# A change to a kernel

A Trainium2 kernel in raw Bass. Each change is traced through the code before it is run; then its result is given, and at the end why.

## The inputs

From the reference program:

~~~python
kernel_name = 'mk_adaln_ffn_d1_seqx_r4_2dda2a'
~~~

The reference program's inputs, by name, type and shape:

~~~text
x: float32 [32, 64, 1024]
itok_B_0_7: int32 [32]
L0_cond_W: float32 [1024, 1024]
L0_cond_Wr: float32 [8, 1024]
L0_cond_A: float32 [8, 16, 1024]
L0_cond_B: float32 [8, 1024, 16]
L0_ffn_lora_A: float32 [8, 16, 1024]
L0_ffn_lora_B: float32 [8, 1024, 16]
L0_ffn_W: float32 [1024, 1024]
L0_ffn_bias: float32 [1024]
L0_ffn_lora_weights: float32 [8]
~~~

## The kernel

This version passes the check below. Parts that the changes do not touch are left out, as marked.

~~~python
import concourse.bass as bass
from concourse import mybir
from contextlib import ExitStack
ROWS, D = 2048, 1024
P = 128
KD = D // P
KH = KD // 2
E, R = 8, 16
ER = E * R
HALF = 512
NH = D // HALF
SEQ = 64
HR = ER + E
SUBS = 2
PAIRS = ROWS // (SUBS * P)
LANG_BIAS = 5.0
SCALING = 2.0
BELOW = -3.0e38
RAW = 4
WARM_UP = 11
KB = 1024
PIECES = [("F00", 0), ("W0", 1), ("F01", 2), ("F02", 3), ("F03", 0), ("W1", 1), ("W2", 2),
          ("F10", 3), ("F11", 0), ("F12", 1), ("F13", 2),
          ("W3", 0), ("W4", 1), ("W5", 0), ("W6", 1), ("W7", 0), ("W8", 1)]
W_ROWS = [0, 4, 1, 5, 2, 6, 3, 8, 7]
W_SLOT = [0, 1, 2, 0, 1, 0, 1, 0, 1]
FT_BANK = [4, 5, 6, 7, 1, 2, 3, 4, 5, 6, 7, 1, 4, 5, 6, 7]
BLOCKS = [(0, 0), (1, 0), (2, 0), (0, 1), (1, 1), (2, 1), (3, 0), (3, 1), (4, 0), (4, 1), (5, 0), (5, 1),
          (6, 0), (6, 1), (7, 0), (8, 0), (8, 1), (7, 1)]
M_BANK = [0, 2, 1, 3, 4, 5] + [n % 6 for n in range(6, len(BLOCKS))]
B11, B21, B22, BF = "B11", "B21", "B22", "BF"
B12 = "B12"
def what_block(n):
    j, h = BLOCKS[n]
    d = W_ROWS[j]
    if d == KD:
        return BF, h
    return (((B11, B12), (B21, B22))[d // KH][h], d % KH)
ACT_READS = {B11: ("hi", "raw"), B21: ("hi", "raw"), B12: ("raw",), B22: ("hi",), BF: ("hi",)}
DVE_READS = {B11: ("lo",), B21: ("lo",), B12: ("t1",), B22: ("lo", "t3"), BF: ("lo",)}
ACT_AFTER, DVE_AFTER = {}, {}
# ... lines 42 to 46 left out
def act_reads_to(n):
    return ACT_AFTER[what_block(n), ACT_READS[what_block(n)[0]][-1]]
def dve_reads_to(n):
    return DVE_AFTER[what_block(n), DVE_READS[what_block(n)[0]][-1]]
T_ORDER = ("T1", "T3", "T2", "T4")
def t_done(name, p):
    return len(T_ORDER) * p + T_ORDER.index(name) + 1
A_KINDS = ("A11", "A12", "A21", "A22")
SPLIT_KINDS = ("A11", "A12", "A22")
S_KINDS = ("S1", "S2", "S3", "S4")
PRODUCTS = ("P1", "P2", "P3", "P4", "P5", "P6", "P7")
LEFT = {"P1": "A11", "P2": "A12", "P3": "S4", "P4": "A22", "P5": "S1", "P6": "S2", "P7": "S3"}
RIGHT = {"P1": B11, "P2": B21, "P3": B22, "P4": "T4", "P5": "T1", "P6": "T2", "P7": "T3"}
def adaln_ffn(nc, xt, xn, ids, w_blocks, wr, a, lora_a, lora_b, ffn_w, bias, lora_weights, out):
    f32, f32r, i32 = mybir.dt.float32, mybir.dt.float32r, mybir.dt.int32
    ALU = mybir.AluOpType
    ACT = mybir.ActivationFunctionType
    AX = mybir.AxisListType
    slot_of, loaded = {}, {}
    fills = [0] * RAW
    for name, slot in PIECES:
        fills[slot] += 1
        slot_of[name], loaded[name] = slot, 16 * fills[slot]
    ctx = ExitStack()
    with ctx:
        def sb(name, shape, dt=f32):
            return ctx.enter_context(nc.sbuf_tensor(name, shape, dt))
        def sem(name):
            return ctx.enter_context(nc.semaphore(name))
        ident = sb("ident", [P, P])
# ... lines 77 to 98 left out
        arena = sb("arena", [P, 201 * KB // 4])
        def at(name, kb, shape, dt=f32):
            return nc.alloc_sbuf_tensor_at(name, shape, dt, offset=base + int(kb * KB))
        T_AT = [12, 40, 68, 96]
        D_AT = [0, 28, 56, 84]
        direct = [at(f"direct{p}", D_AT[p], [P, 2, 3, HALF], f32r) for p in range(KH)]
        diff = [at(f"diff{p}", T_AT[p], [P, 2, 4, HALF], f32r) for p in range(KH)]
        f_hi = [at(f"f{h}_hi", 96 + 32 * h, [P, KD, HALF], f32r) for h in range(NH)]
        f_lo = [at(f"f{h}_lo", 112 + 32 * h, [P, KD, HALF], f32r) for h in range(NH)]
# ... lines 108 to 116 left out
        X_AT = {"A22b": 160, "S2": 164, "A11": 168, "A12": 172, "A22a": 180,
                "S1": 144, "S3": 148, "S4": 152}
        x_op = {k: at(f"x_{k}", kb, [P, 2, KH, P], f32r) for k, kb in X_AT.items()}
        raw = [at(f"raw{s}", 184 + 4 * s, [P, 1024]) for s in range(RAW)]
        x_raw = {k: at(f"raw_{k}", 184 + 2 * i, [P, HALF]) for i, k in enumerate(A_KINDS)}
        bf = at("bf", 192, [P, NH, 2, HALF], f32r)
        m_raw = [at(f"m_raw{p}", kb, [P, 4, HALF]) for p, kb in enumerate((68, 76, 176))]
        m_raw.append(m_raw[2])
        M_SLOT = {"T2": 0, B11: 0, "T4": 1, B21: 1, "T3": 2, B12: 2, "T1": 3}
        lora = at("lora", 56, [P, 4, HALF])
        af_hi, af_lo = at("af_hi", 40, [P, D], f32r), at("af_lo", 44, [P, D], f32r)
        bf_hi, bf_lo = at("bf_hi", 48, [P, D], f32r), at("bf_lo", 52, [P, D], f32r)
        AF_STAGE, BF_STAGE = [0, 2], [1, 3]
        halves = [slice(h * HALF, (h + 1) * HALF) for h in range(NH)]
        s_raw = {k: at(f"raw_{k}", kb, [P, HALF]) for k, kb in (("S1", 176), ("S2", 178), ("S3", 124.5), ("S4", 116.5))}
        def op_of(kind, q):
            return x_op[f"A22{'ab'[q % 2]}" if kind == "A22" else kind]
        ps = ctx.enter_context(nc.psum_tensor("ps", [P, 8, 512], f32))
        H_BANK, T_BANK = [6, 7], 7
        A_BANK, B_BANK, C_BANK = 0, 1, 2
        raw_loaded = [sem(f"raw_loaded{s}") for s in range(RAW)]
# ... lines 138 to 140 left out
        ids_loaded, bias_loaded = sem("ids_loaded"), sem("bias_loaded")
        x_loaded = {k: sem(f"x_loaded_{k}") for k in A_KINDS}
        nat_loaded = [sem(f"nat_loaded{b}") for b in range(2)]
        stored = [sem(f"stored{b}") for b in range(2)]
        af_hi_done, af_lo_done = sem("af_hi_done"), sem("af_lo_done")
        bf_hi_done, bf_lo_done = sem("bf_hi_done"), sem("bf_lo_done")
        ft_product, ft_added, ft_hi_done = sem("ft_product"), sem("ft_added"), sem("ft_hi_done")
        ft0_even_lo, ft0_odd_lo, ft1_lo = sem("ft0_even_lo"), sem("ft0_odd_lo"), sem("ft1_lo")
        w_hi_done, w_lo_done, w_front_lo = sem("w_hi_done"), sem("w_lo_done"), sem("w_front_lo")
        m_product, m_act_read, m_dve_read = sem("m_product"), sem("m_act_read"), sem("m_dve_read")
        t2_raw, t4_raw = sem("t2_raw"), sem("t4_raw")
        t_hi_done, t_lo_done = sem("t_hi_done"), sem("t_lo_done")
        ident_zero, ident_ready = sem("ident_zero"), sem("ident_ready")
        rank_ready, ids_ready, lang_hit, lang_ready = (sem(n) for n in ("rank_ready", "ids_ready", "lang_hit",
                                                                        "lang_ready"))
        x_hi_done = {k: sem(f"x_hi_{k}") for k in SPLIT_KINDS + S_KINDS}
        x_lo_done = {k: sem(f"x_lo_{k}") for k in SPLIT_KINDS + S_KINDS}
        s_summed = {k: sem(f"summed_{k}") for k in S_KINDS}
        product_done = {k: sem(f"done_{k}") for k in PRODUCTS}
        rank11, rank21, rank22, rank12 = (sem(f"rank{n}") for n in (11, 21, 22, 12))
# ... lines 161 to 177 left out
        def _(sp):
            dram = {f"W{n}": w_blocks[d] for n, d in enumerate(W_ROWS)}
            dram |= {f"F{h}{q}": ffn_w[h, q] for h in range(NH) for q in range(KD // 2)}
            def load_low_rank(h):
                sp.dma_start(lora[:, AF_STAGE[h], :], lora_a[:, halves[h]]).then_inc(af_loaded[h], 16)
                sp.dma_start(lora[:, BF_STAGE[h], :], lora_b[:, halves[h]]).then_inc(bf_loaded[h], 16)
                if h == 0:
                    sp.dma_start(coef[:, :], lora_weights.rearrange("(e a) -> e a", a=1)
                                 .unsqueeze(1).to_broadcast([E, R, 1])).then_inc(coef_loaded, 16)
            ended = {"F03": [(ft0_even_lo, 1), (ft0_odd_lo, 1)], "W1": [(w_lo_done, 1), (w_front_lo, 1)],
                     "W2": [(ft0_even_lo, 2), (ft0_odd_lo, 2)], "F10": [(ft0_even_lo, 3), (ft0_odd_lo, 3)],
                     "F11": [(ft0_even_lo, 4), (ft0_odd_lo, 4)], "F12": [(w_lo_done, 2), (w_front_lo, 2)],
                     "F13": [(w_lo_done, 3)], "W3": [(ft1_lo, 4)], "W4": [(ft1_lo, 6)],
                     "W5": [(w_lo_done, 4)], "W6": [(w_lo_done, 5)], "W7": [(w_lo_done, 6)], "W8": [(w_lo_done, 7)]}
            load_low_rank(0)
            for name, slot in PIECES:
                for s, count in ended.get(name, []):
                    sp.wait_ge(s, count)
                sp.dma_start(raw[slot][:, :], dram[name]).then_inc(raw_loaded[slot], 16)
                if name == "F00":
                    load_low_rank(1)
# ... lines 199 to 202 left out
            def load_x(kind, q):
                sp.dma_start(x_raw[kind][:, :], xt[4 * q + A_KINDS.index(kind)]).then_inc(x_loaded[kind], 16)
            def load_nat(q):
                for s in range(SUBS):
                    sp.dma_start(x_nat[:, q % 2, s, :], xn[SUBS * q + s]).then_inc(nat_loaded[q % 2], 16)
            def store(q, n, made):
                s, h = n // 10 - 1, n % 10 - 1
                sp.wait_ge(c_done[n], made)
                sp.dma_start(out[SUBS * q + s, :, halves[h]], x_nat[:, q % 2, s, halves[h]]).then_inc(stored[q % 2], 16)
            sp.wait_ge(w_lo_done, 8)
            load_x("A11", 0)
            load_x("A12", 0)
            sp.wait_ge(w_lo_done, 9)
            load_x("A21", 0)
            load_x("A22", 0)
# ... lines 218 to 251 left out
            for b in range(2):
                sp.wait_ge(stored[b], 64 * PAIRS // 2)
        @block.scalar
        def _(act):
            def hi_af(h):
                act.wait_ge(af_loaded[h], 16)
                nc.scalar.activation(af_hi[:, halves[h]], lora[:, AF_STAGE[h], :], ACT.Copy).then_inc(af_hi_done, 1)
            def hi_bf(h):
                act.wait_ge(coef_loaded, 16)
                act.wait_ge(bf_loaded[h], 16)
                nc.scalar.activation(bf_hi[:, halves[h]], lora[:, BF_STAGE[h], :], ACT.Copy, scale=coef[:, 0:1])\
                  .then_inc(bf_hi_done, 1)
            def hi_ft(h, *chunks):
                for c in chunks:
                    act.wait_ge(ft_added, KD * h + c + 1)
                    nc.scalar.activation(f_hi[h][:, c, :], raw[slot_of[f"F{h}{c // 2}"]][:, halves[c % 2]],
                                         ACT.Copy).then_inc(ft_hi_done, 1)
            def hi_w(n):
                slot = slot_of[f"W{n}"]
                act.wait_ge(raw_loaded[slot], loaded[f"W{n}"])
                if n >= 3:
                    act.wait_ge(m_product, {3: 4, 4: 5, 5: 8, 6: 10, 7: 12, 8: 14}[n])
                nc.scalar.activation(w_hi[W_SLOT[n]][:, :, :].rearrange("p c n -> p (c n)"), raw[slot][:, :],
                                     ACT.Copy).then_inc(w_hi_done, 1)
            def read_block(n):
                kind, p = what_block(n)
                src = ps[:, M_BANK[n], :]
                act.wait_ge(m_product, n + 1)
                for what in ACT_READS[kind]:
                    if what == "raw":
                        if p == 3:
                            act.wait_ge(t_lo_done, t_done({B11: "T2", B21: "T4", B12: "T3"}[kind], 2))
                        dst = m_raw[p][:, M_SLOT[kind], :]
                    elif kind == BF:
                        dst = bf[:, p, 0, :]
                    else:
                        dst = direct[p][:, 0, (B11, B21, B22).index(kind), :]
                    nc.scalar.activation(dst, src, ACT.Copy).then_inc(m_act_read, 1)
            def hi_t(p, *names):
                for name in names:
                    if p == 2:
                        act.wait_ge(t_lo_done, t_done("T4", 1))
                    if p == 3:
                        act.wait_ge(m_product, 16)
                    if name in ("T1", "T3"):
                        act.wait_ge(m_dve_read, DVE_AFTER[(B12, p), "t1"] if name == "T1" else DVE_AFTER[(B22, p), "t3"])
                    else:
                        act.wait_ge(t2_raw if name == "T2" else t4_raw, p + 1)
                    nc.scalar.activation(diff[p][:, 0, T_ORDER.index(name), :], m_raw[p][:, M_SLOT[name], :],
                                         ACT.Copy).then_inc(t_hi_done, 1)
            def hi_x(kind, q):
                if kind in A_KINDS:
                    act.wait_ge(x_loaded[kind], 16 * (q + 1))
                else:
                    act.wait_ge(s_summed[kind], q + 1)
                user = next(k for k in PRODUCTS if LEFT[k] == kind)
                back = 2 if kind == "A22" else 1
                if q >= back:
                    act.wait_ge(product_done[user], q - back + 1)
                nc.scalar.activation(op_of(kind, q)[:, 0, :, :].rearrange("p c n -> p (c n)"),
                                     (x_raw | s_raw)[kind][:, :], ACT.Copy).then_inc(x_hi_done[kind], 1)
            def set_banks(q):
                b, c = (ps[:, 3 * (q % 2) + n, :] for n in (B_BANK, C_BANK))
                if q < 2:
                    act.wait_ge(m_dve_read, dve_reads_to(12 + 3 * q + B_BANK))
                else:
                    act.wait_ge(c_done[21], q - 1)
                if q == 1:
                    act.wait_ge(bf_diff_made, 1)
                act.wait_ge(bias_ready, 1)
                nc.scalar.activation(b, bias_row[:, halves[0]], ACT.Copy).then_inc(b_set, 1)
                if q < 2:
                    act.wait_ge(m_dve_read, dve_reads_to(12 + 3 * q + C_BANK))
                else:
                    act.wait_ge(c_done[12], q - 1)
                nc.scalar.activation(c, bias_row[:, halves[1]], ACT.Copy).then_inc(c_set, 1)
            hi_af(0)
            hi_bf(0)
            hi_af(1)
            hi_ft(0, 0, 1)
            hi_bf(1)
            hi_w(0)
            hi_ft(0, 2, 3, 4, 5, 6, 7)
            hi_w(1)
            hi_w(2)
            read_block(0)
            hi_ft(1, 0, 1, 2, 3)
            read_block(1)
            hi_ft(1, 4, 5, 6, 7)
            read_block(2)
            read_block(3)
            hi_w(3)
            hi_t(0, "T1")
            read_block(4)
# ... lines 346 to 368 left out
            read_block(16)
            act.wait_ge(m_product, 17)
            hi_x("A11", 0)
            hi_x("A12", 0)
            hi_t(3, "T3", "T2", "T4")
            act.wait_ge(t_lo_done, t_done("T4", 3))
            hi_x("A22", 0)
            read_block(17)
# ... lines 377 to 379 left out
            def exp_of_gap(q):
                act.wait_ge(gap_ready, q + 1)
                nc.scalar.activation(expo[:, :], gap[:, :], ACT.Exp).then_inc(expo_ready, 1)
            def hi_g(q):
                act.wait_ge(g_turned, q + 1)
                if q >= 1:
                    act.wait_ge(rank21, q)
                nc.scalar.activation(g_hi[:, :], ps[:, T_BANK, 0:SUBS * P], ACT.Copy).then_inc(g_hi_done, 1)
            for q in range(PAIRS):
                hi_x("S4", q)
                if q == 0:
# ... lines 391 to 395 left out
                    set_banks(1)
                    act.wait_ge(bf_diff_made, 2)
                    nc.scalar.activation(bf_diff[:, 0, :], bf_diff_raw[:, :], ACT.Copy).then_inc(bf_diff_hi_done, 1)
                    hi_x("S2", 1)
                    hi_x("S1", 1)
# ... lines 401 to 413 left out
                    hi_x("S3", q + 1)
        @block.gpsimd
        def _(pool):
            def lo(dst, src, hi, hi_ready, count, done):
                pool.wait_ge(hi_ready, count)
                nc.gpsimd.tensor_tensor(dst, src, hi.bitcast(f32), ALU.subtract).then_inc(done, 1)
            def lo_ft(h, c, done):
                lo(f_lo[h][:, c, :], raw[slot_of[f"F{h}{c // 2}"]][:, halves[c % 2]], f_hi[h][:, c, :],
                   ft_hi_done, KD * h + c + 1, done)
            def lo_w(n, start=0):
                lo(w_lo[W_SLOT[n]][:, start:, :].rearrange("p c n -> p (c n)"), raw[slot_of[f"W{n}"]][:, start * P:],
                   w_hi[W_SLOT[n]][:, start:, :].rearrange("p c n -> p (c n)"), w_hi_done, n + 1, w_lo_done)
            nc.gpsimd.memset(ident[:, :], 0.0).then_inc(ident_zero, 1)
            pool.wait_ge(ident_zero, 1)
            nc.gpsimd.affine_select(out=ident[:, :], in_=ident[:, :], compare_op=ALU.not_equal, fill=1.0,
                                    base=0, pattern=[[-1, P]], channel_multiplier=1).then_inc(ident_ready, 1)
            lo_ft(0, 0, ft0_even_lo)
            lo_w(0, start=KH)
            for c in (2, 4, 6):
                lo_ft(0, c, ft0_even_lo)
            lo_w(1, start=KH)
            lo_w(2)
            for c in range(KD):
                lo_ft(1, c, ft1_lo)
            lo_w(3)
            for n in range(4, KD + 1):
                lo_w(n)
        @block.vector
        def _(dve):
            mult, add, sub, eq = ALU.mult, ALU.add, ALU.subtract, ALU.is_equal
            def lo_af(h):
                dve.wait_ge(af_hi_done, h + 1)
                nc.vector.tensor_tensor(af_lo[:, halves[h]], lora[:, AF_STAGE[h], :],
                                        af_hi[:, halves[h]].bitcast(f32), sub).then_inc(af_lo_done, 1)
            def lo_bf(h):
                dve.wait_ge(bf_hi_done, h + 1)
                nc.vector.scalar_tensor_tensor(out=bf_lo[:, halves[h]], in0=lora[:, BF_STAGE[h], :],
                                               scalar=coef[:, 0:1], in1=bf_hi[:, halves[h]].bitcast(f32),
                                               op0=mult, op1=sub).then_inc(bf_lo_done, 1)
            def add_ft(h, *chunks):
                for c in chunks:
                    piece = f"F{h}{c // 2}"
                    half = raw[slot_of[piece]][:, halves[c % 2]]
                    dve.wait_ge(raw_loaded[slot_of[piece]], loaded[piece])
                    dve.wait_ge(ft_product, KD * h + c + 1)
                    nc.vector.scalar_tensor_tensor(out=half, in0=ps[:, FT_BANK[KD * h + c], :], scalar=SCALING,
                                                   in1=half, op0=mult, op1=add).then_inc(ft_added, 1)
            def lo_ft0(c):
                dve.wait_ge(ft_hi_done, c + 1)
                nc.vector.tensor_tensor(f_lo[0][:, c, :], raw[slot_of[f"F0{c // 2}"]][:, halves[c % 2]],
                                        f_hi[0][:, c, :].bitcast(f32), sub).then_inc(ft0_odd_lo, 1)
            def lo_w_front(n):
                dve.wait_ge(w_hi_done, n + 1)
                nc.vector.tensor_tensor(w_lo[W_SLOT[n]][:, 0:KH, :].rearrange("p c n -> p (c n)"),
                                        raw[slot_of[f"W{n}"]][:, 0:KH * P],
                                        w_hi[W_SLOT[n]][:, 0:KH, :].rearrange("p c n -> p (c n)").bitcast(f32),
                                        sub).then_inc(w_front_lo, 1)
            def read_block(n):
                kind, p = what_block(n)
                src = ps[:, M_BANK[n], :]
                for what in DVE_READS[kind]:
                    if what == "lo":
                        dve.wait_ge(m_act_read, act_reads_to(n))
                        if kind == BF:
                            hi, dst = bf[:, p, 0, :], bf[:, p, 1, :]
                        else:
                            hi, dst = (direct[p][:, i, (B11, B21, B22).index(kind), :] for i in range(2))
                        nc.vector.tensor_tensor(dst, src, hi.bitcast(f32), sub).then_inc(m_dve_read, 1)
                    elif what == "t1":
                        dve.wait_ge(m_act_read, ACT_AFTER[(B12, p), "raw"])
                        if p == 3:
                            dve.wait_ge(t_lo_done, t_done("T1", 2))
                        nc.vector.tensor_tensor(m_raw[p][:, M_SLOT["T1"], :], src, m_raw[p][:, M_SLOT[B11], :], sub)\
                          .then_inc(m_dve_read, 1)
                    else:
                        b12 = m_raw[p][:, M_SLOT[B12], :]
                        nc.vector.tensor_tensor(b12, src, b12, sub).then_inc(m_dve_read, 1)
            def lo_t(p, *names):
                for name in names:
                    i = T_ORDER.index(name)
                    dve.wait_ge(t_hi_done, t_done(name, p))
                    nc.vector.tensor_tensor(diff[p][:, 1, i, :], m_raw[p][:, M_SLOT[name], :],
                                            diff[p][:, 0, i, :].bitcast(f32), sub).then_inc(t_lo_done, 1)
            def t2(p):
                dve.wait_ge(m_dve_read, DVE_AFTER[(B22, p), "t3"])
                dve.wait_ge(m_act_read, ACT_AFTER[(B11, p), "raw"])
                b11, t3 = m_raw[p][:, M_SLOT[B11], :], m_raw[p][:, M_SLOT["T3"], :]
                nc.vector.tensor_tensor(b11, t3, b11, add).then_inc(t2_raw, 1)
            def t4(p):
                dve.wait_ge(t2_raw, p + 1)
                dve.wait_ge(m_act_read, ACT_AFTER[(B21, p), "raw"])
                b21 = m_raw[p][:, M_SLOT[B21], :]
                nc.vector.tensor_tensor(b21, b21, m_raw[p][:, M_SLOT["T2"], :], sub).then_inc(t4_raw, 1)
            def s3(q):
                dve.wait_ge(x_loaded["A11"], 16 * (q + 1))
                dve.wait_ge(x_loaded["A21"], 16 * (q + 1))
                if q >= 1:
                    dve.wait_ge(x_lo_done["S3"], q)
                nc.vector.tensor_tensor(s_raw["S3"][:, :], x_raw["A11"][:, :], x_raw["A21"][:, :], sub)\
                  .then_inc(s_summed["S3"], 1)
            def s1(q):
                dve.wait_ge(x_loaded["A22"], 16 * (q + 1))
                if q >= 1:
                    dve.wait_ge(x_lo_done["S1"], q)
                nc.vector.tensor_tensor(s_raw["S1"][:, :], x_raw["A21"][:, :], x_raw["A22"][:, :], add)\
                  .then_inc(s_summed["S1"], 1)
            def s2(q):
                dve.wait_ge(s_summed["S1"], q + 1)
                if q >= 1:
                    dve.wait_ge(x_lo_done["S2"], q)
                nc.vector.tensor_tensor(s_raw["S2"][:, :], s_raw["S1"][:, :], x_raw["A11"][:, :], sub)\
                  .then_inc(s_summed["S2"], 1)
            def s4(q):
                dve.wait_ge(x_loaded["A12"], 16 * (q + 1))
                dve.wait_ge(s_summed["S2"], q + 1)
                if q >= 1:
                    dve.wait_ge(x_lo_done["S4"], q)
                nc.vector.tensor_tensor(s_raw["S4"][:, :], x_raw["A12"][:, :], s_raw["S2"][:, :], sub)\
                  .then_inc(s_summed["S4"], 1)
            def lo_x(kind, q):
                dve.wait_ge(x_hi_done[kind], q + 1)
                hi, dst = (op_of(kind, q)[:, i, :, :].rearrange("p c n -> p (c n)") for i in range(2))
                nc.vector.tensor_tensor(dst, (x_raw | s_raw)[kind][:, :], hi.bitcast(f32), sub)\
                  .then_inc(x_lo_done[kind], 1)
            lo_af(0)
            lo_bf(0)
            add_ft(0, 0, 1)
            lo_af(1)
            lo_ft0(1)
            lo_bf(1)
            add_ft(0, 2, 3)
            lo_w_front(0)
            add_ft(0, 4)
            lo_ft0(3)
            add_ft(0, 5, 6)
            lo_ft0(5)
            add_ft(0, 7)
            lo_ft0(7)
            lo_w_front(1)
            read_block(0)
            add_ft(1, 0, 1, 2, 3)
            read_block(1)
            add_ft(1, 4, 5, 6, 7)
            read_block(2)
            for e in range(E):
                ins = nc.vector.memset(rank[:, :, e:e + 1], float(E - e))
            ins.then_inc(rank_ready, 1)
            dve.wait_ge(ids_loaded, 16 * P // SEQ)
            nc.vector.tensor_scalar(ids_rank[:, :], ids_raw[:, :], -1.0, float(E), mult, add).then_inc(ids_ready, 1)
            dve.wait_ge(rank_ready, 1)
            dve.wait_ge(ids_ready, 1)
# ... lines 565 to 567 left out
            dve.wait_ge(lang_hit, 1)
            nc.vector.tensor_scalar(lang[:, :, :], lang[:, :, :], LANG_BIAS, None, mult).then_inc(lang_ready, 1)
            read_block(3)
            lo_t(0, "T1")
# ... lines 572 to 611 left out
            def spread(v):
                return v.unsqueeze(2).to_broadcast([P, SUBS, E])
# ... lines 614 to 627 left out
            def choose_two(q):
                for s in range(SUBS):
                    dve.wait_ge(h_product[s], q + 1)
                nc.vector.tensor_tensor(logits[:, :, :], ps[:, H_BANK[0]:H_BANK[0] + SUBS, ER:HR],
                                        lang[:, SUBS * q:SUBS * (q + 1), :], add).then_inc(logits_ready, 1)
                dve.wait_ge(logits_ready, q + 1)
                choose(q, 0, logits)
                nc.vector.scalar_tensor_tensor(out=rest[:, :, :], in0=first[:, :, :], scalar=BELOW,
                                               in1=logits[:, :, :], op0=mult, op1=add).then_inc(rest_ready, 1)
                dve.wait_ge(rest_ready, q + 1)
                choose(q, 1, rest)
                nc.vector.tensor_tensor(gap[:, :], top[:, 1, :], top[:, 0, :], sub).then_inc(gap_ready, 1)
            def gate(q):
                dve.wait_ge(expo_ready, q + 1)
# ... lines 642 to 666 left out
            def add_bank(q, n, bank, done):
                quarter = x_nat[:, q % 2, n // 10 - 1, halves[n % 10 - 1]]
                nc.vector.tensor_tensor(quarter, ps[:, 3 * (q % 2) + bank, :], quarter, add).then_inc(done, 1)
            def add_p1(q):
                dve.wait_ge(nat_loaded[q % 2], 32 * (q // 2 + 1))
                dve.wait_ge(product_done["P1"], q + 1)
                add_bank(q, 11, B_BANK, with_p1)
            def add_p6(q):
                dve.wait_ge(product_done["P6"], q + 1)
                add_bank(q, 12, B_BANK, with_p6)
            def add_p5(q):
                dve.wait_ge(product_done["P5"], q + 1)
                add_bank(q, 22, C_BANK, with_p5)
            def lo_g(q):
                dve.wait_ge(g_hi_done, q + 1)
                nc.vector.tensor_tensor(g_lo[:, :], ps[:, T_BANK, 0:SUBS * P], g_hi[:, :].bitcast(f32), sub)\
                  .then_inc(g_lo_done, 1)
# ... lines 684 to 743 left out
                add_bank(q, 21, B_BANK, c_done[21])
        @block.tensor
        def _(pe):
            def ft(h, *chunks):
                for c in chunks:
                    n = KD * h + c
                    before = [m for m in range(n) if FT_BANK[m] == FT_BANK[n]]
                    if before:
                        pe.wait_ge(ft_added, before[-1] + 1)
                    cols, dst = slice(c * P, (c + 1) * P), ps[:, FT_BANK[n], :]
                    pe.wait_ge(bf_hi_done, h + 1)
                    pe.wait_ge(af_hi_done, c // 4 + 1)
                    nc.tensor.matmul(dst, af_hi[:, cols], bf_hi[:, halves[h]], start=True, stop=False)
                    pe.wait_ge(af_lo_done, c // 4 + 1)
                    nc.tensor.matmul(dst, af_lo[:, cols], bf_hi[:, halves[h]], start=False, stop=False)
                    pe.wait_ge(bf_lo_done, h + 1)
                    nc.tensor.matmul(dst, af_hi[:, cols], bf_lo[:, halves[h]], start=False, stop=True)\
                      .then_inc(ft_product, 1)
            def m_block(n, arriving=False, two_makers=False):
                j, h = BLOCKS[n]
                hi, lo, dst = w_hi[W_SLOT[j]], w_lo[W_SLOT[j]], ps[:, M_BANK[n], :]
                before = [m for m in range(n) if M_BANK[m] == M_BANK[n]]
                if before:
                    pe.wait_ge(m_act_read, act_reads_to(before[-1]))
                    pe.wait_ge(m_dve_read, dve_reads_to(before[-1]))
                if j >= 2 and h == 0:
                    pe.wait_ge(w_lo_done, j + 1)
                for c in range(KD):
                    if arriving and h == 0:
                        if c in (2, 4):
                            ft(1, c // 2 + 1)
                        pe.wait_ge(ft_hi_done, c + 1)
                    if two_makers and c % KH == 0:
                        pe.wait_ge(w_lo_done if c else w_front_lo, j + 1)
                    if arriving and h == 1:
                        pe.wait_ge(ft1_lo, c + 1)
                    nc.tensor.matmul(dst, lo[:, c, :], f_hi[h][:, c, :], start=(c == 0), stop=False)
                    if arriving and h == 0:
                        pe.wait_ge(ft0_odd_lo if c % 2 else ft0_even_lo, c // 2 + 1)
                    nc.tensor.matmul(dst, hi[:, c, :], f_lo[h][:, c, :], start=False, stop=False)
                for c in range(KD):
                    ins = nc.tensor.matmul(dst, hi[:, c, :], f_hi[h][:, c, :], start=False, stop=(c == KD - 1))
                ins.then_inc(m_product, 1)
            pe.wait_ge(ident_ready, 1)
            for _ in range(WARM_UP):
                nc.tensor.matmul(ps[:, 7, 0:P], ident[:, :], ident[:, :], start=True, stop=True)
            ft(0, *range(KD))
            ft(1, 0, 1)
            m_block(0, arriving=True, two_makers=True)
            pe.wait_ge(ft_added, KD)
            m_block(1, two_makers=True)
            ft(1, *range(4, KD))
            pe.wait_ge(ft_added, KD + 4)
            m_block(2)
            pe.wait_ge(ft_added, NH * KD)
            m_block(3, arriving=True)
            for n in range(4, len(BLOCKS)):
                m_block(n)
            def right(name, c, i):
                if name in T_ORDER:
                    return diff[c][:, i, T_ORDER.index(name), :]
                return direct[c][:, i, (B11, B21, B22).index(name), :]
            def features(q):
                for s in range(SUBS):
                    dst = ps[:, H_BANK[s], 0:HR]
                    for c in range(KD):
# ... lines 810 to 818 left out
                        ins = nc.tensor.matmul(dst, x_raw[kind][:, k * P:(k + 1) * P], aw[:, c, :],
                                               start=(c == 0), stop=(c == KD - 1))
                    ins.then_inc(h_product[s], 1)
            def product(q, name, bank, first):
                x, dst = op_of(LEFT[name], q), ps[:, 3 * (q % 2) + bank, :]
                pe.wait_ge(x_lo_done[LEFT[name]], q + 1)
                n = 0
                for terms in (((1, 0), (0, 1)), ((0, 0),)):
                    for c in range(KH):
                        for i, j in terms:
                            ins = nc.tensor.matmul(dst, x[:, i, c, :], right(RIGHT[name], c, j),
                                                   start=(first and n == 0), stop=(n == 3 * KH - 1),
                                                   skip_group_check=True)
                            n += 1
                ins.then_inc(product_done[name], 1)
            def low_rank(q, g, factor, bank, done):
                dst, cols = ps[:, 3 * (q % 2) + bank, :], slice(g * P, (g + 1) * P)
                pe.wait_ge(g_lo_done, q + 1)
                nc.tensor.matmul(dst, g_lo[:, cols], factor[0], start=False, stop=False, skip_group_check=True)
                nc.tensor.matmul(dst, g_hi[:, cols], factor[1], start=False, stop=False, skip_group_check=True)
                nc.tensor.matmul(dst, g_hi[:, cols], factor[0], start=False, stop=True, skip_group_check=True)\
                  .then_inc(done, 1)
            bf1, bf2 = ([bf[:, h, i, :] for i in range(2)] for h in range(NH))
            bf12 = [bf_diff[:, i, :] for i in range(2)]
            def turn(q):
                pe.wait_ge(gh_ready, q + 1)
                for g in range(SUBS):
                    ins = nc.tensor.transpose(ps[:, T_BANK, g * P:(g + 1) * P], gh[:, g, :], ident[:, :])
                ins.then_inc(g_turned, 1)
            for q in range(PAIRS):
                pe.wait_ge(b_set, q + 1)
                product(q, "P1", B_BANK, False)
# ... lines 851 to 855 left out
                if q == 0:
                    pe.wait_ge(aw_loaded, 32)
                    features(0)
                    pe.wait_ge(t_lo_done, t_done("T4", KH - 1))
                pe.wait_ge(with_p1, q + 1)
                product(q, "P6", B_BANK, False)
# ... lines 862 to 882 left out
def kernel(x, itok_B_0_7, L0_cond_W, L0_cond_Wr, L0_cond_A, L0_cond_B, L0_ffn_lora_A, L0_ffn_lora_B, L0_ffn_W,
# ... lines 884 to 906 left out
    for name, v in arrays.items():
        v = np.ascontiguousarray(v)
        given[f"in_{name}"] = v
        args.append(nc.dram_tensor(f"in_{name}", v.shape, mybir.dt.from_np(v.dtype), kind="ExternalInput").ap())
    args.append(nc.dram_tensor("out_t", (ROWS // P, P, D), mybir.dt.float32, kind="ExternalOutput").ap())
# ... lines 912 to 915 left out
~~~

## The check

Each version is built for the chip and then run in the instruction-level simulator with its race detector on. The run must end, and the outputs must be finite and agree with the reference within bounds. A version can fail by a data race, a semaphore race, a deadlock, NaN or inf, wrong values, a read of memory that it has not written, or a refusal by the build. The simulator fills memory that was never written with NaN and refuses most reads of bytes that still belong to an earlier tile.

## Change 1, to the kernel above

~~~diff
--- before.py
+++ after.py
@@ -17,14 +17,14 @@
 SCALING = 2.0
 BELOW = -3.0e38
 RAW = 4
-WARM_UP = 11
+WARM_UP = (5, 6, 7, 1, 2, 3, 4, 5, 6, 7)
 KB = 1024
 PIECES = [("F00", 0), ("W0", 1), ("F01", 2), ("F02", 3), ("F03", 0), ("W1", 1), ("W2", 2),
           ("F10", 3), ("F11", 0), ("F12", 1), ("F13", 2),
           ("W3", 0), ("W4", 1), ("W5", 0), ("W6", 1), ("W7", 0), ("W8", 1)]
 W_ROWS = [0, 4, 1, 5, 2, 6, 3, 8, 7]
 W_SLOT = [0, 1, 2, 0, 1, 0, 1, 0, 1]
-FT_BANK = [4, 5, 6, 7, 1, 2, 3, 4, 5, 6, 7, 1, 4, 5, 6, 7]
+FT_BANK = [4, 5, 6, 7, 1, 2, 3, 4, 5, 6, 7, 4, 5, 6, 7, 4]
 BLOCKS = [(0, 0), (1, 0), (2, 0), (0, 1), (1, 1), (2, 1), (3, 0), (3, 1), (4, 0), (4, 1), (5, 0), (5, 1),
           (6, 0), (6, 1), (7, 0), (8, 0), (8, 1), (7, 1)]
 M_BANK = [0, 2, 1, 3, 4, 5] + [n % 6 for n in range(6, len(BLOCKS))]
@@ -58,7 +58,7 @@
 LEFT = {"P1": "A11", "P2": "A12", "P3": "S4", "P4": "A22", "P5": "S1", "P6": "S2", "P7": "S3"}
 RIGHT = {"P1": B11, "P2": B21, "P3": B22, "P4": "T4", "P5": "T1", "P6": "T2", "P7": "T3"}
 def adaln_ffn(nc, xt, xn, ids, w_blocks, wr, a, lora_a, lora_b, ffn_w, bias, lora_weights, out):
-    f32, f32r, i32 = mybir.dt.float32, mybir.dt.float32r, mybir.dt.int32
+    f32, f32r, i32, bf16 = mybir.dt.float32, mybir.dt.float32r, mybir.dt.int32, mybir.dt.bfloat16
     ALU = mybir.AluOpType
     ACT = mybir.ActivationFunctionType
     AX = mybir.AxisListType
@@ -124,6 +124,7 @@
         m_raw.append(m_raw[2])
         M_SLOT = {"T2": 0, B11: 0, "T4": 1, B21: 1, "T3": 2, B12: 2, "T1": 3}
         lora = at("lora", 56, [P, 4, HALF])
+        nothing = at("nothing", 68, [P, HALF], bf16)
         af_hi, af_lo = at("af_hi", 40, [P, D], f32r), at("af_lo", 44, [P, D], f32r)
         bf_hi, bf_lo = at("bf_hi", 48, [P, D], f32r), at("bf_lo", 52, [P, D], f32r)
         AF_STAGE, BF_STAGE = [0, 2], [1, 3]
@@ -144,13 +145,14 @@
         stored = [sem(f"stored{b}") for b in range(2)]
         af_hi_done, af_lo_done = sem("af_hi_done"), sem("af_lo_done")
         bf_hi_done, bf_lo_done = sem("bf_hi_done"), sem("bf_lo_done")
-        ft_product, ft_added, ft_hi_done = sem("ft_product"), sem("ft_added"), sem("ft_hi_done")
-        ft0_even_lo, ft0_odd_lo, ft1_lo = sem("ft0_even_lo"), sem("ft0_odd_lo"), sem("ft1_lo")
+        ft_set, ft_product, ft_hi_done, ft_lo_done = (sem(n) for n in ("ft_set", "ft_product", "ft_hi_done",
+                                                                       "ft_lo_done"))
         w_hi_done, w_lo_done, w_front_lo = sem("w_hi_done"), sem("w_lo_done"), sem("w_front_lo")
         m_product, m_act_read, m_dve_read = sem("m_product"), sem("m_act_read"), sem("m_dve_read")
         t2_raw, t4_raw = sem("t2_raw"), sem("t4_raw")
         t_hi_done, t_lo_done = sem("t_hi_done"), sem("t_lo_done")
         ident_zero, ident_ready = sem("ident_zero"), sem("ident_ready")
+        nothing_ready, warmed_up = sem("nothing_ready"), sem("warmed_up")
         rank_ready, ids_ready, lang_hit, lang_ready = (sem(n) for n in ("rank_ready", "ids_ready", "lang_hit",
                                                                         "lang_ready"))
         x_hi_done = {k: sem(f"x_hi_{k}") for k in SPLIT_KINDS + S_KINDS}
@@ -184,10 +186,9 @@
                 if h == 0:
                     sp.dma_start(coef[:, :], lora_weights.rearrange("(e a) -> e a", a=1)
                                  .unsqueeze(1).to_broadcast([E, R, 1])).then_inc(coef_loaded, 16)
-            ended = {"F03": [(ft0_even_lo, 1), (ft0_odd_lo, 1)], "W1": [(w_lo_done, 1), (w_front_lo, 1)],
-                     "W2": [(ft0_even_lo, 2), (ft0_odd_lo, 2)], "F10": [(ft0_even_lo, 3), (ft0_odd_lo, 3)],
-                     "F11": [(ft0_even_lo, 4), (ft0_odd_lo, 4)], "F12": [(w_lo_done, 2), (w_front_lo, 2)],
-                     "F13": [(w_lo_done, 3)], "W3": [(ft1_lo, 4)], "W4": [(ft1_lo, 6)],
+            ended = {"F03": [(ft_set, 2)], "W1": [(w_lo_done, 1), (w_front_lo, 1)], "W2": [(ft_set, 4)],
+                     "F10": [(ft_set, 6)], "F11": [(ft_set, 8)], "F12": [(w_lo_done, 2), (w_front_lo, 2)],
+                     "F13": [(w_lo_done, 3)], "W3": [(ft_set, KD + 4)], "W4": [(ft_set, KD + 6)],
                      "W5": [(w_lo_done, 4)], "W6": [(w_lo_done, 5)], "W7": [(w_lo_done, 6)], "W8": [(w_lo_done, 7)]}
             load_low_rank(0)
             for name, slot in PIECES:
@@ -255,17 +256,29 @@
         def _(act):
             def hi_af(h):
                 act.wait_ge(af_loaded[h], 16)
-                nc.scalar.activation(af_hi[:, halves[h]], lora[:, AF_STAGE[h], :], ACT.Copy).then_inc(af_hi_done, 1)
+                nc.scalar.activation(af_hi[:, halves[h]], lora[:, AF_STAGE[h], :], ACT.Copy, scale=SCALING)\
+                  .then_inc(af_hi_done, 1)
             def hi_bf(h):
                 act.wait_ge(coef_loaded, 16)
                 act.wait_ge(bf_loaded[h], 16)
                 nc.scalar.activation(bf_hi[:, halves[h]], lora[:, BF_STAGE[h], :], ACT.Copy, scale=coef[:, 0:1])\
                   .then_inc(bf_hi_done, 1)
+            def set_ft(h, *chunks):
+                for c in chunks:
+                    n, piece = KD * h + c, f"F{h}{c // 2}"
+                    before = [m for m in range(n) if FT_BANK[m] == FT_BANK[n]]
+                    if before:
+                        act.wait_ge(ft_lo_done, before[-1] + 1)
+                    if n == 0:
+                        act.wait_ge(warmed_up, 1)
+                    act.wait_ge(raw_loaded[slot_of[piece]], loaded[piece])
+                    nc.scalar.activation(ps[:, FT_BANK[n], :], raw[slot_of[piece]][:, halves[c % 2]], ACT.Copy)\
+                      .then_inc(ft_set, 1)
             def hi_ft(h, *chunks):
                 for c in chunks:
-                    act.wait_ge(ft_added, KD * h + c + 1)
-                    nc.scalar.activation(f_hi[h][:, c, :], raw[slot_of[f"F{h}{c // 2}"]][:, halves[c % 2]],
-                                         ACT.Copy).then_inc(ft_hi_done, 1)
+                    act.wait_ge(ft_product, KD * h + c + 1)
+                    nc.scalar.activation(f_hi[h][:, c, :], ps[:, FT_BANK[KD * h + c], :], ACT.Copy)\
+                      .then_inc(ft_hi_done, 1)
             def hi_w(n):
                 slot = slot_of[f"W{n}"]
                 act.wait_ge(raw_loaded[slot], loaded[f"W{n}"])
@@ -327,15 +340,26 @@
                 nc.scalar.activation(c, bias_row[:, halves[1]], ACT.Copy).then_inc(c_set, 1)
             hi_af(0)
             hi_bf(0)
+            set_ft(0, 0, 1)
             hi_af(1)
-            hi_ft(0, 0, 1)
             hi_bf(1)
+            hi_ft(0, 0)
+            set_ft(0, 2)
+            hi_ft(0, 1)
+            set_ft(0, 3)
             hi_w(0)
-            hi_ft(0, 2, 3, 4, 5, 6, 7)
+            set_ft(0, 4)
+            hi_ft(0, 2)
+            set_ft(0, 5)
+            hi_ft(0, 3)
+            set_ft(0, 6, 7)
+            hi_ft(0, 4, 5, 6, 7)
             hi_w(1)
+            set_ft(1, 0, 1, 2, 3)
             hi_w(2)
             read_block(0)
             hi_ft(1, 0, 1, 2, 3)
+            set_ft(1, 4, 5, 6, 7)
             read_block(1)
             hi_ft(1, 4, 5, 6, 7)
             read_block(2)
@@ -417,9 +441,6 @@
             def lo(dst, src, hi, hi_ready, count, done):
                 pool.wait_ge(hi_ready, count)
                 nc.gpsimd.tensor_tensor(dst, src, hi.bitcast(f32), ALU.subtract).then_inc(done, 1)
-            def lo_ft(h, c, done):
-                lo(f_lo[h][:, c, :], raw[slot_of[f"F{h}{c // 2}"]][:, halves[c % 2]], f_hi[h][:, c, :],
-                   ft_hi_done, KD * h + c + 1, done)
             def lo_w(n, start=0):
                 lo(w_lo[W_SLOT[n]][:, start:, :].rearrange("p c n -> p (c n)"), raw[slot_of[f"W{n}"]][:, start * P:],
                    w_hi[W_SLOT[n]][:, start:, :].rearrange("p c n -> p (c n)"), w_hi_done, n + 1, w_lo_done)
@@ -427,41 +448,28 @@
             pool.wait_ge(ident_zero, 1)
             nc.gpsimd.affine_select(out=ident[:, :], in_=ident[:, :], compare_op=ALU.not_equal, fill=1.0,
                                     base=0, pattern=[[-1, P]], channel_multiplier=1).then_inc(ident_ready, 1)
-            lo_ft(0, 0, ft0_even_lo)
             lo_w(0, start=KH)
-            for c in (2, 4, 6):
-                lo_ft(0, c, ft0_even_lo)
             lo_w(1, start=KH)
-            lo_w(2)
-            for c in range(KD):
-                lo_ft(1, c, ft1_lo)
-            lo_w(3)
-            for n in range(4, KD + 1):
+            for n in range(2, KD + 1):
                 lo_w(n)
         @block.vector
         def _(dve):
             mult, add, sub, eq = ALU.mult, ALU.add, ALU.subtract, ALU.is_equal
             def lo_af(h):
                 dve.wait_ge(af_hi_done, h + 1)
-                nc.vector.tensor_tensor(af_lo[:, halves[h]], lora[:, AF_STAGE[h], :],
-                                        af_hi[:, halves[h]].bitcast(f32), sub).then_inc(af_lo_done, 1)
+                nc.vector.scalar_tensor_tensor(out=af_lo[:, halves[h]], in0=lora[:, AF_STAGE[h], :], scalar=SCALING,
+                                               in1=af_hi[:, halves[h]].bitcast(f32), op0=mult, op1=sub)\
+                  .then_inc(af_lo_done, 1)
             def lo_bf(h):
                 dve.wait_ge(bf_hi_done, h + 1)
                 nc.vector.scalar_tensor_tensor(out=bf_lo[:, halves[h]], in0=lora[:, BF_STAGE[h], :],
                                                scalar=coef[:, 0:1], in1=bf_hi[:, halves[h]].bitcast(f32),
                                                op0=mult, op1=sub).then_inc(bf_lo_done, 1)
-            def add_ft(h, *chunks):
+            def lo_ft(h, *chunks):
                 for c in chunks:
-                    piece = f"F{h}{c // 2}"
-                    half = raw[slot_of[piece]][:, halves[c % 2]]
-                    dve.wait_ge(raw_loaded[slot_of[piece]], loaded[piece])
-                    dve.wait_ge(ft_product, KD * h + c + 1)
-                    nc.vector.scalar_tensor_tensor(out=half, in0=ps[:, FT_BANK[KD * h + c], :], scalar=SCALING,
-                                                   in1=half, op0=mult, op1=add).then_inc(ft_added, 1)
-            def lo_ft0(c):
-                dve.wait_ge(ft_hi_done, c + 1)
-                nc.vector.tensor_tensor(f_lo[0][:, c, :], raw[slot_of[f"F0{c // 2}"]][:, halves[c % 2]],
-                                        f_hi[0][:, c, :].bitcast(f32), sub).then_inc(ft0_odd_lo, 1)
+                    dve.wait_ge(ft_hi_done, KD * h + c + 1)
+                    nc.vector.tensor_tensor(f_lo[h][:, c, :], ps[:, FT_BANK[KD * h + c], :],
+                                            f_hi[h][:, c, :].bitcast(f32), sub).then_inc(ft_lo_done, 1)
             def lo_w_front(n):
                 dve.wait_ge(w_hi_done, n + 1)
                 nc.vector.tensor_tensor(w_lo[W_SLOT[n]][:, 0:KH, :].rearrange("p c n -> p (c n)"),
@@ -535,25 +543,19 @@
                 hi, dst = (op_of(kind, q)[:, i, :, :].rearrange("p c n -> p (c n)") for i in range(2))
                 nc.vector.tensor_tensor(dst, (x_raw | s_raw)[kind][:, :], hi.bitcast(f32), sub)\
                   .then_inc(x_lo_done[kind], 1)
+            nc.vector.memset(nothing[:, :], 0.0).then_inc(nothing_ready, 1)
             lo_af(0)
             lo_bf(0)
-            add_ft(0, 0, 1)
             lo_af(1)
-            lo_ft0(1)
             lo_bf(1)
-            add_ft(0, 2, 3)
+            lo_ft(0, 0, 1)
             lo_w_front(0)
-            add_ft(0, 4)
-            lo_ft0(3)
-            add_ft(0, 5, 6)
-            lo_ft0(5)
-            add_ft(0, 7)
-            lo_ft0(7)
+            lo_ft(0, 2, 3, 4, 5, 6, 7)
             lo_w_front(1)
             read_block(0)
-            add_ft(1, 0, 1, 2, 3)
+            lo_ft(1, 0, 1, 2, 3)
             read_block(1)
-            add_ft(1, 4, 5, 6, 7)
+            lo_ft(1, 4, 5, 6, 7)
             read_block(2)
             for e in range(E):
                 ins = nc.vector.memset(rank[:, :, e:e + 1], float(E - e))
@@ -747,18 +749,18 @@
             def ft(h, *chunks):
                 for c in chunks:
                     n = KD * h + c
-                    before = [m for m in range(n) if FT_BANK[m] == FT_BANK[n]]
-                    if before:
-                        pe.wait_ge(ft_added, before[-1] + 1)
                     cols, dst = slice(c * P, (c + 1) * P), ps[:, FT_BANK[n], :]
                     pe.wait_ge(bf_hi_done, h + 1)
                     pe.wait_ge(af_hi_done, c // 4 + 1)
-                    nc.tensor.matmul(dst, af_hi[:, cols], bf_hi[:, halves[h]], start=True, stop=False)
+                    pe.wait_ge(ft_set, n + 1)
+                    nc.tensor.matmul(dst, af_hi[:, cols], bf_hi[:, halves[h]], start=False, stop=False,
+                                     skip_group_check=True)
                     pe.wait_ge(af_lo_done, c // 4 + 1)
-                    nc.tensor.matmul(dst, af_lo[:, cols], bf_hi[:, halves[h]], start=False, stop=False)
+                    nc.tensor.matmul(dst, af_lo[:, cols], bf_hi[:, halves[h]], start=False, stop=False,
+                                     skip_group_check=True)
                     pe.wait_ge(bf_lo_done, h + 1)
-                    nc.tensor.matmul(dst, af_hi[:, cols], bf_lo[:, halves[h]], start=False, stop=True)\
-                      .then_inc(ft_product, 1)
+                    nc.tensor.matmul(dst, af_hi[:, cols], bf_lo[:, halves[h]], start=False, stop=True,
+                                     skip_group_check=True).then_inc(ft_product, 1)
             def m_block(n, arriving=False, two_makers=False):
                 j, h = BLOCKS[n]
                 hi, lo, dst = w_hi[W_SLOT[j]], w_lo[W_SLOT[j]], ps[:, M_BANK[n], :]
@@ -770,32 +772,28 @@
                     pe.wait_ge(w_lo_done, j + 1)
                 for c in range(KD):
                     if arriving and h == 0:
-                        if c in (2, 4):
-                            ft(1, c // 2 + 1)
                         pe.wait_ge(ft_hi_done, c + 1)
                     if two_makers and c % KH == 0:
                         pe.wait_ge(w_lo_done if c else w_front_lo, j + 1)
                     if arriving and h == 1:
-                        pe.wait_ge(ft1_lo, c + 1)
+                        pe.wait_ge(ft_lo_done, KD + c + 1)
                     nc.tensor.matmul(dst, lo[:, c, :], f_hi[h][:, c, :], start=(c == 0), stop=False)
                     if arriving and h == 0:
-                        pe.wait_ge(ft0_odd_lo if c % 2 else ft0_even_lo, c // 2 + 1)
+                        pe.wait_ge(ft_lo_done, c + 1)
                     nc.tensor.matmul(dst, hi[:, c, :], f_lo[h][:, c, :], start=False, stop=False)
                 for c in range(KD):
                     ins = nc.tensor.matmul(dst, hi[:, c, :], f_hi[h][:, c, :], start=False, stop=(c == KD - 1))
                 ins.then_inc(m_product, 1)
-            pe.wait_ge(ident_ready, 1)
-            for _ in range(WARM_UP):
-                nc.tensor.matmul(ps[:, 7, 0:P], ident[:, :], ident[:, :], start=True, stop=True)
+            pe.wait_ge(nothing_ready, 1)
+            for bank in WARM_UP:
+                ins = nc.tensor.matmul(ps[:, bank, :], nothing[:, 0:P], nothing[:, :], start=True, stop=True)
+            ins.then_inc(warmed_up, 1)
             ft(0, *range(KD))
-            ft(1, 0, 1)
             m_block(0, arriving=True, two_makers=True)
-            pe.wait_ge(ft_added, KD)
+            ft(1, *range(KH))
             m_block(1, two_makers=True)
-            ft(1, *range(4, KD))
-            pe.wait_ge(ft_added, KD + 4)
+            ft(1, *range(KH, KD))
             m_block(2)
-            pe.wait_ge(ft_added, NH * KD)
             m_block(3, arriving=True)
             for n in range(4, len(BLOCKS)):
                 m_block(n)
@@ -841,6 +839,8 @@
             bf1, bf2 = ([bf[:, h, i, :] for i in range(2)] for h in range(NH))
             bf12 = [bf_diff[:, i, :] for i in range(2)]
             def turn(q):
+                if q == 0:
+                    pe.wait_ge(ident_ready, 1)
                 pe.wait_ge(gh_ready, q + 1)
                 for g in range(SUBS):
                     ins = nc.tensor.transpose(ps[:, T_BANK, g * P:(g + 1) * P], gh[:, g, :], ident[:, :])
~~~

### Trace

1. The hunks in order.
 - `WARM_UP` becomes ten bank numbers. `FT_BANK[11:]` becomes 4, 5, 6, 7, 4.
 - `bf16` and `nothing` are added, the latter 1 KiB at 68 KB.
 - Semaphores `ft_set`, `ft_lo_done`, `nothing_ready` and `warmed_up` arrive; `ft_added`, `ft0_even_lo`, `ft0_odd_lo` and `ft1_lo` go, so the total is unchanged.
 - SP: the `ended` waits for F slots become `ft_set`.
 - ScalarE: `hi_af` scales by 2, `set_ft` is new, `hi_ft` reads PSUM, and the call order changes.
 - GpSimd: `lo_ft` is removed.
 - VectorE: `lo_af` scales, `lo_ft` reads PSUM, `add_ft` goes, and a memset of `nothing` is added.
 - TensorE: `ft` has no start, `m_block` waits change, the warm-up is new, the `ft` calls move, and `ident_ready` moves to `turn`.

2. `nothing` sits at 68..69 KB, inside `m_raw[0]` (68..76) and `diff[2]` (68..84). VectorE writes it, `nothing_ready` goes to 1, TensorE reads it, and `warmed_up` goes to 1. The first printed overwrite is ScalarE's `read_block(0)` into `M_SLOT[B11]` = 0, also at 68 KB. ScalarE has waited on `warmed_up` in `set_ft` n=0 and on `m_product` 1. That orders write, read and overwrite. Allocations in lines 108 to 116 are left out.

3. Operands of the warm-up: stationary [128,128] and moving [128,512], both bf16, output one full bank in fp32. Both are legal shapes, and the result is 0. Banks 5, 6, 7, 1, 2, 3, 4, 5, 6, 7 cover every bank in `FT_BANK` (1 to 7).

4. Do the `start=False` products add to what ScalarE wrote? By the Trainium skill's PSUM page, ScalarE writes leave the written bits alone, and a matmul without the first flag adds where the bit is set and overwrites where it is clear. The warm-up sets the bits on all 512 columns and all four quadrants. Here bits could be lost only by a later start in the same bank. Before the last `ft`, n=15, TensorE issues `m_block(0)` in bank 0 and `m_block(1)` in bank 2. Bank 2 hosts only n=5, already done. Banks 4 to 7 see no start until `m_block(4)`. `stop=True` clears nothing. So n=0, n=7, n=11 and n=15, all in bank 4, all accumulate on the copy.

5. Could the last warm-up write land after `set_ft`? The increment is on the last warm-up matmul, and the TensorE page states that matmuls complete in program order. `set_ft` waits only at n=0, but later sets follow it on the same ScalarE queue. Closed by `act.wait_ge(warmed_up, 1)`.

6. Bank reuse. `set_ft` n=7 (bank 4, previous 0) waits for `ft_lo_done` 1; n=8 (bank 5, previous 1) for 2; n=11 (bank 4, previous 7) for 8; n=12 (bank 5, previous 8) for 9; n=15 (bank 4, previous 11) for 12. VectorE calls `lo_ft` in order 0..15, so each count names its chunk. Within a chunk the chain is `ft_set`, `ft_product`, `ft_hi_done`, `ft_lo_done`, so no two engines hold one bank together.

7. `m_block` banks: block 1 takes bank 2, block 2 bank 1, block 3 bank 3. The removed `ft_added` waits matter here. `m_block(0)` with `arriving` reaches `pe.wait_ge(ft_lo_done, c + 1)` with c=7, so 8; chunks 4, 5 and 6 are finished. Block 4 takes bank 4 and block 5 bank 5; `m_block(3)`, with h=1, waits for `ft_lo_done` 16. Blocks 1 and 2 use only f0. Block 3's f_hi[1] reads are covered because each `lo_ft` waits on `ft_hi_done`.

8. Raw slots. Only ScalarE's `set_ft` reads F pieces now.
 - F03 overwrites F00 after `ft_set` 2; W2 overwrites F01 after 4; F10 overwrites F02 after 6; F11 overwrites F03 after 8.
 - W3 overwrites F11 after 12 (chunks 2, 3 of h=1); W4 overwrites F12 after 14 (chunks 4, 5).
 - F12 follows W1 with both lo counts at 2; F13 follows W2 with `w_lo_done` 3.
 `set_ft` waits for its `raw_loaded` value before the increment that releases the next load, so no later DMA can fill that wait. `bf` (192..200) covers raw2 and raw3; its first write waits on block 15's product, long after the F13 and F10 reads.

9. Does anything wait in a circle? ScalarE sets 0 and 1 after F00 and the warm-up. `hi_ft(0,0)` needs product 1, which needs af, bf hi and lo; VectorE makes the lo parts before its first `lo_ft`, and ScalarE the hi parts before `hi_ft(0,0)`. `hi_w(0)` follows set 3, needing W0, loaded without a wait. `set_ft(0,6,7)` needs F03 (`ft_set` 2) and lo 1. `hi_ft` up to 7 needs product 8, and TensorE runs `ft(0)` before any block.

10. Middle part: `hi_w(1)` needs W1, hence `w_lo_done` 1 and `w_front_lo` 1, both fed by `hi_w(0)`. `set_ft(1,0..3)` needs lo 8, which depends only on products up to 8. `hi_w(2)` needs W2, already queued earlier. `read_block(0)` needs block 0, whose lo 8, `w_lo_done` 1 and `w_front_lo` 1 exist. `hi_ft(1,0..3)` needs `ft(1, *range(KH))`, issued before block 1, with `ft_set` 12 done.

11. Last part: `set_ft(1,4..7)` needs F12 (w counts 2; `lo_w_front(1)` precedes VectorE's `read_block(0)`) and F13 (`w_lo_done` 3, from `hi_w(2)` done earlier), plus lo 9..12, which VectorE reaches after `read_block(0)`. Block 1 and then `ft(1,4..7)` follow with sets 13..16 issued before ScalarE's `read_block(1)`. Block 3 then gets lo 16, and `hi_w(3)` gets `m_product` 4. No cycle forms.

12. Values: before, W + 2·(A·B); now W plus (2A)·B, with af_hi = round(2A) and af_lo = 2A − af_hi. Printed uses of af lie only in `ft`. Doubling is exact. VectorE's `lo_ft` has one PSUM input and SBUF output, and GpSimd loses work without touching PSUM.

13. `ident_ready`: GpSimd still fills `ident`; the first printed read is the transpose in `turn`, now behind the q=0 wait. The lines around the `turn` calls and in `features` are left out. GpSimd's `lo_w` keeps `w_hi_done` n+1, and `hi_w` for n>=3 still waits for the block that frees the slot.

14. The riskiest new access is the accumulation onto ScalarE-written banks; it is closed by the full-width warm-up over `WARM_UP` plus `act.wait_ge(warmed_up, 1)`, with no start in those banks in between. No fault was found; a pass is forecast.

Verdict before the run: it passes the check (chance of passing: 88 in 100).

### Result

The version passed the check. It also gave the right result on a Trainium2 chip.

## Why change 1 passed

A near version failed with a data race:

~~~text
PsumBankConflict: PSUM bank conflict (core 0): PE WRITE(ps) and the earlier DVE READ(ps) both use PSUM bank 3, partitions 0-31, and nothing orders them: the earlier instruction is DVE instruction #20 and engine PE is only synchronized with DVE instructions through #19.
Prior Instruction I-842 : DVE TensorTensor wait:S[ft_hi_done]>=12 out=[dt.float32r@f1_lo_60_set+1536:[[4096, 128], [1, 512]]] in=[dt.float32@ps_set+1536:[[4096, 128], [1, 512]], dt.float32@f1_hi_58_set+1536:[[4096, 128], [1, 512]]] op=AluOpType.subtract  update:S[ft_lo_done]++1
[cut]
~~~

From that version to this one:

~~~diff
--- before.py
+++ after.py
@@ -25,5 +25,5 @@
 W_ROWS = [0, 4, 1, 5, 2, 6, 3, 8, 7]
 W_SLOT = [0, 1, 2, 0, 1, 0, 1, 0, 1]
-FT_BANK = [4, 5, 6, 7, 1, 2, 3, 4, 5, 6, 7, 3, 4, 5, 6, 7]
+FT_BANK = [4, 5, 6, 7, 1, 2, 3, 4, 5, 6, 7, 4, 5, 6, 7, 4]
 BLOCKS = [(0, 0), (1, 0), (2, 0), (0, 1), (1, 1), (2, 1), (3, 0), (3, 1), (4, 0), (4, 1), (5, 0), (5, 1),
           (6, 0), (6, 1), (7, 0), (8, 0), (8, 1), (7, 1)]
~~~

The easiest place to break was the handover of a bank from the `ft` chunks to an M block. The deciding rule is that TensorE may write a bank only after VectorE's read of it is ordered; the checker's message and the PSUM skill page both state it.

`m_block(3)` writes bank 3, and before its first matmul it waits only for `ft_lo_done` 9 (`KD + c + 1`, c=0). In the near version `FT_BANK[11]` was 3, so that bank's last VectorE read was chunk 11, which needs 12. ScalarE's set of chunk 15 (bank 7, previous chunk 10) carried only 11. Counting VectorE's calls, chunk 10 is #19 and chunk 11 is #20, as in "only synchronized with DVE instructions through #19".

With `FT_BANK` ending 4, 5, 6, 7, 4, bank 3's last chunk is 6, covered since `m_block(0)` waited for 8. Chunk 11 sits in bank 4, first used by block 4, after `m_block(3)` has waited for 16. Banks 1 and 2 end at chunks 4 and 5.

The accumulation onto ScalarE's copies holds because `WARM_UP` sets the written bits of banks 1 to 7 full width, and no start falls in a chunk's bank before that chunk's products (skill page). The chip run's right result agrees.

The trace in hindsight. Steps 6 and 7 decided it: "finished" at 8 for chunks 4, 5 and 6, and `ft_lo_done` 16 before block 4. Step 7 did not spell out that bank 3's last chunk is 6, the point on which the near version failed.

One false detail, step 8: "its first write waits on block 15's product". `W_ROWS[7]` is 8, so the first BF block is (7, 0), n=14, and the wait is `m_product` 15; the conclusion stands.

Step 2 leaves open the allocations in the left-out lines, and step 13 the left-out `features` and `turn` calls. The pass shows no fault from either in the simulator, and the chip's right result agrees.

To carry over. When PSUM chunks are remapped to banks, take for each bank the last reader under the new map and compare its count with the value the next user has waited for before its first write, not by its end.
